# A change to a kernel

A Trainium2 kernel in raw Bass for eight cores. Each change is traced through the code before it is run; then its result is given, and at the end why.

## The inputs

From the reference program:

~~~python
kernel_name = 'mk_adj_preln_d1_adj_r2_ed9cec'
_drawn_inputs = setup_inputs
def setup_inputs(seed: int=0):
    np.random.seed(seed)
    _w = jnp.asarray
    def _rec_inputs():
        import jax
        import jax.numpy as jnp
        _gk = jax.random.key(seed)
        x = -0.0004039 + 1 * jax.random.normal(jax.random.fold_in(_gk, 1), (64, 128, 384), jnp.float32)
        _a = jax.random.bernoulli(jax.random.fold_in(_gk, 2), 0.015625, (64, 128, 128))
        _a = jnp.logical_or(_a, jnp.swapaxes(_a, -1, -2))
        _a = jnp.logical_or(_a, jnp.eye(128, dtype=bool))
        _af = _a.astype(jnp.float32)
        adj = _af
        return (x, adj)
    x, adj = _rec_inputs()
    def _L0_gnn_setup():
        import jax, jax.numpy as jnp
        import numpy as np
        B, S, H, L = (32, 256, 384, 2)
        def _layer_norm(z, a, b, eps=0.001):
            mu = jnp.mean(z, axis=-1, keepdims=True)
            sigma = jnp.std(z, axis=-1, keepdims=True, ddof=1)
            return (z - mu) / (sigma + eps) * a + b
        key = jax.random.key(seed)
        ks = jax.random.split(key, 6)
        hidden_state = jax.random.normal(ks[0], (B, S, H), dtype=jnp.float32)
        adjacency_matrix = (jax.random.uniform(ks[1], (B, S, S)) < 0.2).astype(jnp.float32)
        W_left = 0.05 * jax.random.normal(ks[2], (L, H, H), dtype=jnp.float32)
        W_right = 0.05 * jax.random.normal(ks[3], (L, H, H), dtype=jnp.float32)
        W_lin = 0.05 * jax.random.normal(ks[4], (L, H, H), dtype=jnp.float32)
        b_lin = jnp.zeros((L, H), dtype=jnp.float32)
        ln_a = jnp.ones((L, H), dtype=jnp.float32)
        ln_b = jnp.zeros((L, H), dtype=jnp.float32)
        return {'hidden_state': hidden_state, 'adjacency_matrix': adjacency_matrix, 'W_left': W_left, 'W_right': W_right, 'W_lin': W_lin, 'b_lin': b_lin, 'ln_a': ln_a, 'ln_b': ln_b}
    _L0_gnn_all = _L0_gnn_setup()
    _L0_gnn_in = {k: v for k, v in _L0_gnn_all.items() if k in ('W_left', 'W_right', 'W_lin', 'b_lin', 'ln_a', 'ln_b')}
    del _L0_gnn_all
    return {'x': x, 'adj': adj, 'L0_gnn_W_left': _L0_gnn_in['W_left'], 'L0_gnn_W_right': _L0_gnn_in['W_right'], 'L0_gnn_W_lin': _L0_gnn_in['W_lin'], 'L0_gnn_b_lin': _L0_gnn_in['b_lin'], 'L0_gnn_ln_a': _L0_gnn_in['ln_a'], 'L0_gnn_ln_b': _L0_gnn_in['ln_b']}
def setup_inputs(seed=0):
    import zlib
    import numpy as np
    out = dict(_drawn_inputs(seed))
    spreads = {'L0_gnn_b_lin': (0.0, 0.1), 'L0_gnn_ln_a': (1.0, 0.2), 'L0_gnn_ln_b': (0.0, 0.1)}
    factors = {}
    for name, (base, spread) in spreads.items():
        noise = np.random.default_rng([zlib.crc32(name.encode()), seed]).standard_normal(out[name].shape)
        drawn = base * np.exp(spread * noise) if base else spread * noise
        out[name] = jnp.asarray(drawn.astype(out[name].dtype))
    for name, factor in factors.items():
        out[name] = (out[name] * factor).astype(out[name].dtype)
    return out
~~~

## The kernel

This version passes the check below. Parts that the changes do not touch are left out, as marked.

~~~python
import concourse.bass as bass
from concourse import mybir
from contextlib import ExitStack
def adj_gnn_kernel(nc, x, adj, adj_turned, W_left, W_right, W_lin_turned, b_lin, ln_a, ln_b, out):
    f32 = mybir.dt.float32
    f32r = mybir.dt.float32r
    ALU = mybir.AluOpType
    ACT = mybir.ActivationFunctionType
    BATCHES, S, H = x.shape
    LAYERS = W_left.shape[0]
    GROUP = 4
    GROUPS = BATCHES // GROUP
    TURNS = LAYERS * GROUPS
    LAST = TURNS - 1
    PAIRS = GROUP // 2
    CH = H // 128
    COLS = GROUP * S
    HW = H + 2
    BLOCKS = 2 * CH
    INV_TEMPER = 1.0 / float(H) ** 0.5
    DDOF = (H / (H - 1.0)) ** 0.5
    EPS_LN, EPS_IN, EPS_SUM = 1e-3, 1e-5, 1e-10
    WARM = 9
    HI, LO = 0, 1
    PASSES = ((HI, HI), (HI, LO), (LO, HI))
    WEIGHTS_LAST = ((HI, HI), (LO, HI), (HI, LO))
    LEFT, RIGHT, LIN = range(3)
    WEIGHTS = ((0, LIN), (0, LEFT), (0, RIGHT), (1, LEFT), (1, RIGHT), (1, LIN))
    RAWS = 3
    def layer_of(t):
        return t // GROUPS
    def group_of(t):
        return t % GROUPS
    x_g = x.rearrange("(g b) s h -> g s b h", b=GROUP)
# ... lines 35 to 38 left out
    with ctx:
        def sb(name, shape, dt=f32):
            return ctx.enter_context(nc.sbuf_tensor(name, shape, dt))
        def sem(name):
            return ctx.enter_context(nc.semaphore(name))
        def sems(name, n):
            return [sem(f"{name}{i}") for i in range(n)]
        w_raw = sb("w_raw", [128, RAWS, CH, H])
        w = [sb(f"w{p}", [128, LAYERS, 3, CH, H], f32r) for p in (HI, LO)]
        bias_row = sb("bias_row", [128, LAYERS, H])
        bias_half = [sb(f"bias_half{p}", [128, H], f32r) for p in (HI, LO)]
        mean_of_rows = sb("mean_of_rows", [128, 128], f32r)
        a_row = sb("a_row", [128, H])
# ... lines 52 to 57 left out
        half_pow = sb("half_pow", [128, GROUP])
# ... lines 59 to 69 left out
        hT_full = sb("hT_full", [128, CH, COLS])
# ... lines 71 to 79 left out
        c_mv = sb("c_mv", [128, GROUP, 2])
        c_eps = sb("c_eps", [128, GROUP])
        c_std = sb("c_std", [128, GROUP])
        c_den = sb("c_den", [128, GROUP])
        c_inv = sb("c_inv", [128, GROUP])
        c_shift = sb("c_shift", [128, GROUP])
        bank = ctx.enter_context(nc.psum_tensor("bank", [128, 8, COLS], f32))
        TURN_BANK = 7
        def project_bank(k, first=0, end=GROUP):
            return bank[:, k % 3 + (3 if first else 0), 0:(end - first) * S]
        def blocks_done(t, k, first=0):
            return BLOCKS * (t + first // 2) + k + 1
        def linear_bank(t, b):
            if t == LAST:
                return bank[:, (TURN_BANK, 1, TURN_BANK, 3)[b]]
            return bank[:, 3 + b if t == 0 else 3 + b % 2]
        def units(t):
            return ((0, 2), (2, 3), (3, 4)) if t == LAST else ((0, 2), (2, 4))
        def unit_done(t, b):
            return PAIRS * t + [u + 1 for u, (first, end) in enumerate(units(t)) if first <= b < end][0]
        def score_bank(t, u):
            first, end = units(t)[u]
            return bank[:, (0, 0, 1)[u] if t == LAST else 5 + u, 0:(end - first) * 2 * S]
        LAST_CONTEXT = (2, 6, 4, 5)
        def context_bank(t, b):
            return bank[:, LAST_CONTEXT[b] if t == LAST else 3 + b]
        def x_turn_bank(g, b):
            return bank[:, (TURN_BANK, 0, 1, 2)[b] if g == 0 else TURN_BANK]
        def z_turn_bank(c):
            return bank[:, 4 if c == 1 else TURN_BANK]
# ... lines 110 to 112 left out
        raw_loaded = sems("raw_loaded", len(WEIGHTS))
        bias_loaded = sem("bias_loaded")
        vec_loaded = sem("vec_loaded")
        row_loaded = sem("row_loaded")
# ... lines 117 to 120 left out
        weight_hi = sems("weight_hi", len(WEIGHTS))
        weight_lo = sems("weight_lo", len(WEIGHTS))
# ... lines 123 to 150 left out
        context_mm = sem("context_mm")
        ctx_stats = sem("ctx_stats")
        ctx_moments = sem("ctx_moments")
        ctx_eps = sem("ctx_eps")
        ctx_std = sem("ctx_std")
        ctx_den = sem("ctx_den")
        ctx_inv = sem("ctx_inv")
        ctx_shift = sem("ctx_shift")
        ctx_normed_act = sem("ctx_normed_act")
        ctx_normed_dve = sem("ctx_normed_dve")
# ... lines 161 to 163 left out
        zturn_lo = sem("zturn_lo")
# ... lines 165 to 168 left out
        last_relu = sem("last_relu")
        last_done = sem("last_done")
        block = ctx.enter_context(nc.Block())
        VECS = 16 * 2
        ROWS = 16 * 3
        OUT_PARTS = ((out_done, 1, 0, 0, 2), (out_done, 2, 0, 2, 4), (out_done, 3, 1, 0, 2), (out_done, 4, 1, 2, 3),
                     (out_done, 5, 1, 3, 4))
        @block.sync
        def _(sp):
            def load_raw(n):
                layer, m = WEIGHTS[n]
                sp.dma_start(w_raw[:, n % RAWS], (W_left, W_right, W_lin_turned)[m][layer].rearrange(
                    "(c p) h -> p c h", p=128)).then_inc(raw_loaded[n], 16)
            def load_x0(b):
                sp.dma_start(x_in[0][:, b, :], x_g[0][:, b]).then_inc(x0_loaded[b], 16)
            def load_adj(g):
                sp.dma_start(adjT[:, g], adjT_g[g]).then_inc(adj_loaded[g], 16)
                sp.dma_start(adj_in[:, g], adj_g[g]).then_inc(adj_loaded[g], 16)
            def load_lin0(c):
                sp.dma_start(w_raw[:, 0, c], W_lin_turned[0][c * 128:(c + 1) * 128, :]).then_inc(lin0_loaded[c], 16)
            load_x0(0)
            load_x0(1)
            load_lin0(0)
            load_lin0(1)
            load_x0(2)
            load_lin0(2)
            load_x0(3)
            load_raw(1)
            load_raw(2)
            for b in range(GROUP):
                sp.dma_start(x_in[1][:, b, :], x_g[1][:, b]).then_inc(x1_loaded[b], 16)
                if b == 1:
                    sp.dma_start(bias_row[:, 0], b_lin[0:1, :].to_broadcast([128, H])).then_inc(bias_loaded, 16)
            load_adj(0)
            with nc.allow_non_contiguous_dma("a few hundred words, once"):
                sp.dma_start(a_col[:, :], ln_a[0].rearrange("(c p) -> p c", p=128)).then_inc(vec_loaded, 16)
                sp.dma_start(b_col[:, :], ln_b[0].rearrange("(c p) -> p c", p=128)).then_inc(vec_loaded, 16)
            load_adj(1)
            sp.dma_start(bias_row[:, 1], b_lin[1:2, :].to_broadcast([128, H])).then_inc(row_loaded, 16)
            sp.dma_start(a_row[:, :], ln_a[1:2, :].to_broadcast([128, H])).then_inc(row_loaded, 16)
            sp.dma_start(b_row[:, :], ln_b[1:2, :].to_broadcast([128, H])).then_inc(row_loaded, 16)
            for n in range(RAWS, len(WEIGHTS)):
                if n == RAWS:
                    for c in range(CH):
                        sp.wait_ge(lin0_lo[c], 1)
                else:
                    sp.wait_ge(weight_lo[n - RAWS], 1)
                load_raw(n)
            for done, count, g, first, end in OUT_PARTS:
                sp.wait_ge(done, count)
                sp.dma_start(out_g[g][:, first:end], z[g][:, first:end, :]).then_inc(out_stored, 16)
            sp.wait_ge(out_stored, 16 * len(OUT_PARTS))
        @block.tensor
        def _(pe):
            def warm(products):
                pe.wait_ge(const_ready, 1)
                for _ in range(products):
                    pe.matmul(bank[:, 3, 0:128], ident[:, :], ident[:, :], start=True, stop=True)
            def x_turn(g, b):
                pe.wait_ge(x_normed, GROUP * g + b + 1)
                if g:
                    pe.wait_ge(xturn_lo, GROUP + b if b else 1)
                for c in range(CH):
                    mm = pe.transpose(x_turn_bank(g, b)[:, c * 128:(c + 1) * 128],
                                      z[g][:, b, c * 128:(c + 1) * 128], ident[:, :])
                mm.then_inc(xturn_mm, 1)
# ... lines 235 to 247 left out
            def wait_hT(t, half, b=None):
                g = group_of(t)
                if layer_of(t) == 0:
                    pe.wait_ge((xturn_hi, xturn_lo)[half], GROUP * g + (GROUP if b is None else b + 1))
                else:
                    pe.wait_ge((zturn_hi, zturn_lo)[half], CH * (g + 1))
            def project(t, k, first=0, end=GROUP):
                layer, g = layer_of(t), group_of(t)
                m, c = divmod(k, CH)
                n = WEIGHTS.index((layer, m))
                if t == 0 and k < 3:
                    pe.wait_ge(xturn_lo, k + 2)
                elif first and k < 3:
                    pe.wait_ge(ctx_normed_dve, 2 * (t - 1) + k + 1)
                else:
                    pe.wait_ge(project_lo, blocks_done(t, k, first) - 3)
                i = 0
                for ws, hs in PASSES:
                    if k == 0 and hs == HI and ws == HI:
                        wait_hT(t, HI)
                    if k == 0 and hs == LO:
                        wait_hT(t, LO)
                    if c == 0 and ws == LO:
                        pe.wait_ge(weight_lo[n], 1)
                    if c == 0 and ws == HI and hs == HI:
                        pe.wait_ge(weight_hi[n], 1)
                    for o in range(CH):
                        mm = pe.matmul(project_bank(k, first, end), w[ws][:, layer, m, o, c * 128:(c + 1) * 128],
                                       hT[g][hs][:, o, first * S:end * S], start=(i == 0), stop=(i == 3 * CH - 1))
                        i += 1
                mm.then_inc(project_mm, 1)
            def linear(t, b, turn_within=None):
                layer, g = layer_of(t), group_of(t)
                n = WEIGHTS.index((layer, LIN))
                if t == LAST:
                    if b == 1:
                        pe.wait_ge(project_lo, blocks_done(t, 4))
                    elif b == 2:
                        pe.wait_ge(linear_full, GROUP * t + 1)
                    elif b == 3:
                        pe.wait_ge(project_lo, blocks_done(t, 3, 2))
                elif t > 0:
                    if b < 2:
                        pe.wait_ge(ctx_normed_act, 2 * (t - 1) + b + 1)
                        if b == 1 and layer_of(t - 1) == 0:
                            pe.wait_ge(zturn_full, CH * group_of(t - 1) + 2)
                    else:
                        pe.wait_ge(linear_full, GROUP * t + b - 1)
                own_bias = (t, b) == (LAST, GROUP - 1)
                if own_bias:
                    pe.wait_ge(const_base, 6)
                    pe.wait_ge(bias_hi, 1)
                    pe.wait_ge(bias_lo, 1)
                    for half in (HI, LO):
                        pe.matmul(linear_bank(t, b)[:, 0:H], mean_of_rows[:, :], bias_half[half][:, :],
                                  start=(half == HI), stop=False)
                i = 0
                for hs, ws in WEIGHTS_LAST if t == 0 else PASSES:
                    if i == 2 * CH and turn_within is not None:
                        x_turn(*turn_within)
                    if t == 0 and ws == HI:
                        wait_hT(t, hs, b)
                    if b == 0 and n != 0 and (hs, ws) != (LO, HI):
                        pe.wait_ge((weight_hi, weight_lo)[ws][n], 1)
                    for c in range(CH):
                        mm = pe.matmul(linear_bank(t, b)[:, 0:H], hT[g][hs][:, c, b * S:(b + 1) * S],
                                       w[ws][:, layer, LIN, c, :], start=(i == 0 and not own_bias),
                                       stop=(i == 3 * CH - 1))
                        i += 1
                mm.then_inc(linear_mm, 1)
            def first_linears():
                def product(b, hs, ws, c, start=False, stop=False):
                    return pe.matmul(linear_bank(0, b)[:, 0:H], hT[0][hs][:, c, b * S:(b + 1) * S],
                                     w[ws][:, 0, LIN, c, :], start=start, stop=stop)
                for c in range(CH):
                    pe.wait_ge(weight_hi[0], c + 1)
                    for b in range(2):
                        if c == 0:
# ... lines 326 to 340 left out
            def score_part(t, u, b, c):
                first = units(t)[u][0]
                for i, (hs, ns) in enumerate(PASSES):
                    mm = pe.matmul(score_bank(t, u)[:, (b - first) * 2 * S:(b - first + 1) * 2 * S],
                                   hT[group_of(t)][hs][:, c, b * S:(b + 1) * S],
                                   nT[ns][:, c, b, :, :].rearrange("p m i -> p (m i)"),
                                   start=(c == 0 and i == 0), stop=(c == CH - 1 and i == 2))
                return mm
# ... lines 349 to 375 left out
            def context(t, b):
                if t == LAST:
                    if b == 1:
                        pe.wait_ge(ctx_normed_dve, 2 * (t - 1) + GROUP)
                    else:
                        pe.wait_ge(project_lo, blocks_done(t, (5, 0, 4, 5)[b], b))
                else:
                    if b < 2:
                        pe.wait_ge(linear_full, GROUP * t + (b + 1 if t == 0 else b + 3))
                    else:
                        pe.wait_ge(score_sum, PAIRS * t + b - 1)
                for i, (es, ls) in enumerate(PASSES):
                    if i == 0:
                        pe.wait_ge(exp_hi, unit_done(t, b))
                        pe.wait_ge(linear_hi, GROUP * t + b + 1)
# ... lines 391 to 395 left out
                    mm = pe.matmul(context_bank(t, b)[:, 0:wide], expT[es][:, b, :], h_lin[ls][:, b, 0:wide],
                                   start=(i == 0), stop=(i == 2))
                mm.then_inc(context_mm, 1)
            warm(WARM)
            x_turn(0, 0)
# ... lines 401 to 453 left out
        def _(act):
            def weight(n):
                layer, m = WEIGHTS[n]
                act.wait_ge(raw_loaded[n], 16)
                act.activation(w[HI][:, layer, m], w_raw[:, n % RAWS], ACT.Copy).then_inc(weight_hi[n], 1)
            def first_linear_weight(c):
                act.wait_ge(lin0_loaded[c], 16)
                act.activation(w[HI][:, 0, LIN, c], w_raw[:, 0, c], ACT.Copy).then_inc(weight_hi[0], 1)
            def x_turn(g, b):
                act.wait_ge(xturn_mm, GROUP * g + b + 1)
                act.activation(hT[g][HI][:, :, b * S:(b + 1) * S],
                               x_turn_bank(g, b)[:, 0:H].rearrange("p (c s) -> p c s", c=CH),
                               ACT.Relu).then_inc(xturn_hi, 1)
            def x_normalise(b):
                act.wait_ge(x_shifted, b // 2 + 1)
                act.activation(z[1][:, b, :], x_in[1][:, b, :], ACT.Identity, bias=x_shift[:, b:b + 1],
                               scale=x_rstd[:, 1, b:b + 1]).then_inc(x_normed, 1)
            def z_turn(g, c):
                act.wait_ge(zturn_mm, CH * g + c + 1)
                act.activation(hT[g][HI][:, c, :], z_turn_bank(c), ACT.Relu, bias=b_col[:, c:c + 1],
                               scale=a_col[:, c:c + 1]).then_inc(zturn_hi, 1)
                if g:
                    act.wait_ge(zturn_lo, CH * (g - 1) + c + 1)
                act.activation(hT_full[:, c], z_turn_bank(c), ACT.Relu, bias=b_col[:, c:c + 1],
                               scale=a_col[:, c:c + 1]).then_inc(zturn_full, 1)
            def project(t, k, first=0, end=GROUP):
                m, c = divmod(k, CH)
                act.wait_ge(project_mm, blocks_done(t, k, first))
                act.activation(nT[HI][:, c, first:end, m, :],
                               project_bank(k, first, end).rearrange("p (b i) -> p b i", i=S),
                               ACT.Copy).then_inc(project_hi, 1)
            def linear(t, b):
                act.wait_ge(linear_full, GROUP * t + b + 1)
                act.activation(h_lin[HI][:, b, 0:H], lin_full[:, b, :], ACT.Copy).then_inc(linear_hi, 1)
            def linear_with_bias(t, b):
                act.wait_ge(linear_mm, GROUP * t + b + 1)
                act.activation(h_lin[HI][:, b, 0:H], linear_bank(t, b)[:, 0:H], ACT.Copy).then_inc(linear_hi, 1)
            def exponent(t, u):
                first, end = units(t)[u]
                act.wait_ge(score_sum, PAIRS * t + u + 1)
                act.activation(e_full[:, first:end], u_sum[:, first:end], ACT.Exp,
                               scale=INV_TEMPER).then_inc(score_exp, 1)
            def exponent_high(t, u):
                own = slice(*units(t)[u])
                act.wait_ge(exp_masked, PAIRS * t + u + 1)
                act.activation(expT[HI][:, own, :], em_full[:, own], ACT.Copy).then_inc(exp_hi, 1)
            def normalise(t, b):
                act.wait_ge(ctx_shift, t + 1)
                act.activation(z[group_of(t)][:, b, :], context_bank(t, b)[:, 0:H], ACT.Identity,
                               bias=c_shift[:, b:b + 1], scale=c_inv[:, b:b + 1]).then_inc(ctx_normed_act, 1)
            first_linear_weight(0)
            x_turn(0, 0)
# ... lines 506 to 532 left out
            for t in range(1, LAST):
# ... lines 534 to 554 left out
                exponent_high(t, 1)
                linear(t, 3)
                if t == 1:
                    act.wait_ge(row_loaded, ROWS)
                    act.activation(bias_half[HI][:, :], bias_row[:, LAYERS - 1, :], ACT.Copy).then_inc(bias_hi, 1)
            for k in range(BLOCKS):
                project(LAST, k, 0, 2)
            linear(LAST, 0)
            exponent(LAST, 0)
            linear(LAST, 1)
            exponent_high(LAST, 0)
            linear(LAST, 2)
            for k in range(BLOCKS):
                project(LAST, k, 2, 4)
            exponent(LAST, 1)
            exponent_high(LAST, 1)
            exponent(LAST, 2)
            exponent_high(LAST, 2)
            linear_with_bias(LAST, 3)
        @block.vector
        def _(dve):
            def weight(n):
                layer, m = WEIGHTS[n]
                dve.wait_ge(weight_hi[n], 1)
                dve.tensor_tensor(w[LO][:, layer, m], w_raw[:, n % RAWS], w[HI][:, layer, m].bitcast(f32),
                                  ALU.subtract).then_inc(weight_lo[n], 1)
            def first_linear_weight(c):
                dve.wait_ge(weight_hi[0], c + 1)
                dve.tensor_tensor(w[LO][:, 0, LIN, c], w_raw[:, 0, c], w[HI][:, 0, LIN, c].bitcast(f32),
                                  ALU.subtract).then_inc(lin0_lo[c], 1)
            def x_statistics(g, b):
                if g == 0:
                    dve.wait_ge(x0_loaded[b], 16)
                else:
                    dve.wait_ge(x1_loaded[b], 16)
                dve.bn_stats(x_bn[:, g, b, :], x_in[g][:, b, :]).then_inc(x_stats, 1)
            def x_moment(g, b):
                dve.wait_ge(x_stats, GROUP * g + b + 1)
                dve.bn_aggr(x_mv[:, g, b, :], x_bn[:, g, b, :]).then_inc(x_moments, 1)
            def x_epsilon(g, first, end):
                dve.wait_ge(x_moments, GROUP * g + end)
                dve.tensor_scalar(x_var[:, g, first:end], x_mv[:, g, first:end, 1], EPS_IN, None,
                                  ALU.add).then_inc(x_vareps, 1)
            def x_shift_of(first, end, done):
                own = slice(first, end)
                dve.wait_ge(x_scale, done)
                dve.scalar_tensor_tensor(out=x_shift[:, own], in0=x_mv[:, 1, own, 0], scalar=-1.0,
                                         in1=x_rstd[:, 1, own], op0=ALU.mult, op1=ALU.mult).then_inc(x_shifted, 1)
            def x_normalise(b):
                g = 0
                dve.wait_ge(x_scale, b + 1)
                dve.tensor_scalar(z[g][:, b, :], x_in[g][:, b, :], x_mv[:, g, b, 0:1], x_rstd[:, g, b:b + 1],
                                  ALU.subtract, ALU.mult).then_inc(x_normed, 1)
            def x_turn(g, b):
                dve.wait_ge(xturn_hi, GROUP * g + b + 1)
                own = slice(b * S, (b + 1) * S)
                dve.scalar_tensor_tensor(out=hT[g][LO][:, :, own],
                                         in0=x_turn_bank(g, b)[:, 0:H].rearrange("p (c s) -> p c s", c=CH), scalar=0.0,
                                         in1=hT[g][HI][:, :, own].bitcast(f32), op0=ALU.max,
                                         op1=ALU.subtract).then_inc(xturn_lo, 1)
            def z_turn(g, c):
                dve.wait_ge(zturn_hi, CH * g + c + 1)
                dve.wait_ge(zturn_full, CH * g + c + 1)
                dve.tensor_tensor(hT[g][LO][:, c, :], hT_full[:, c], hT[g][HI][:, c, :].bitcast(f32),
                                  ALU.subtract).then_inc(zturn_lo, 1)
            def project(t, k, first=0, end=GROUP):
                m, c = divmod(k, CH)
                dve.wait_ge(project_hi, blocks_done(t, k, first))
                dve.tensor_tensor(nT[LO][:, c, first:end, m, :],
                                  project_bank(k, first, end).rearrange("p (b i) -> p b i", i=S),
                                  nT[HI][:, c, first:end, m, :].bitcast(f32), ALU.subtract).then_inc(project_lo, 1)
            def linear_sum(t, b):
                dve.wait_ge(linear_mm, GROUP * t + b + 1)
                dve.tensor_tensor(lin_full[:, b, :], linear_bank(t, b)[:, 0:H], bias_row[:, layer_of(t), :],
                                  ALU.add).then_inc(linear_full, 1)
            def linear_low(t, b):
                dve.wait_ge(linear_hi, GROUP * t + b + 1)
                dve.tensor_tensor(h_lin[LO][:, b, 0:H], lin_full[:, b, :], h_lin[HI][:, b, 0:H].bitcast(f32),
                                  ALU.subtract).then_inc(linear_lo, 1)
            def linear_low_with_bias(t, b):
                dve.wait_ge(linear_hi, GROUP * t + b + 1)
                dve.tensor_tensor(h_lin[LO][:, b, 0:H], linear_bank(t, b)[:, 0:H], h_lin[HI][:, b, 0:H].bitcast(f32),
                                  ALU.subtract).then_inc(linear_lo, 1)
            def score_mask(t, u):
                g = group_of(t)
                first, end = units(t)[u]
                dve.wait_ge(score_mm, PAIRS * t + u + 1)
                if u == 0:
                    dve.wait_ge(const_ready, 3)
                    dve.wait_ge(mask_made, 3 * (g + 1))
                side = score_bank(t, u).rearrange("p (b m i) -> p b m i", m=2, i=128)
                dve.copy_predicated(out=side[:, :, 0, :], mask=tri[:, :].bitcast(mybir.dt.uint32).unsqueeze(1)
                                    .to_broadcast([128, end - first, 128]),
                                    data=side[:, :, 1, :]).then_inc(score_merged, 1)
            def score_add(t, u):
                first, end = units(t)[u]
                side = score_bank(t, u).rearrange("p (b m i) -> p b m i", m=2, i=128)
                dve.wait_ge(score_merged, PAIRS * t + u + 1)
                dve.tensor_tensor(u_sum[:, first:end], side[:, :, 0, :], mask[:, group_of(t), first:end],
                                  ALU.mult).then_inc(score_sum, 1)
            def exponent_mask(t, u):
                own = slice(*units(t)[u])
                dve.wait_ge(score_exp, PAIRS * t + u + 1)
                dve.tensor_tensor(em_full[:, own], e_full[:, own], adjT[:, group_of(t), own, :],
                                  ALU.mult).then_inc(exp_masked, 1)
            def exponent_low(t, u):
                own = slice(*units(t)[u])
                dve.wait_ge(exp_hi, PAIRS * t + u + 1)
                dve.tensor_tensor(expT[LO][:, own, :], em_full[:, own], expT[HI][:, own, :].bitcast(f32),
                                  ALU.subtract).then_inc(exp_lo, 1)
            def context_stats(t, b):
                dve.wait_ge(context_mm, GROUP * t + b + 1)
                dve.bn_stats(c_bn[:, b, :], context_bank(t, b)[:, 0:H]).then_inc(ctx_stats, 1)
            def context_moments(t, first, end):
                dve.wait_ge(context_mm, GROUP * t + end)
                if t == LAST:
                    for b in range(first, end):
                        dve.tensor_scalar(c_eps[:, b:b + 1], context_bank(t, b)[:, H:H + 1], EPS_SUM, EPS_LN,
                                          ALU.add, ALU.mult).then_inc(ctx_eps, 1)
                else:
                    dve.tensor_scalar(c_eps[:, first:end], bank[:, 3 + first:3 + end, H], EPS_SUM, EPS_LN,
                                      ALU.add, ALU.mult).then_inc(ctx_eps, end - first)
                dve.wait_ge(ctx_stats, GROUP * t + end)
                for b in range(first, end):
                    dve.bn_aggr(c_mv[:, b, :], c_bn[:, b, :]).then_inc(ctx_moments, 1)
            def context_scale(t, first, end, done):
                own = slice(first, end)
                dve.wait_ge(ctx_std, done)
                dve.wait_ge(ctx_eps, GROUP * t + end)
                dve.scalar_tensor_tensor(out=c_den[:, own], in0=c_std[:, own], scalar=DDOF, in1=c_eps[:, own],
                                         op0=ALU.mult, op1=ALU.add).then_inc(ctx_den, 1)
                dve.wait_ge(ctx_den, done)
                dve.reciprocal(c_inv[:, own], c_den[:, own]).then_inc(ctx_inv, 1)
            def context_shift(t, first, end, done):
                own = slice(first, end)
                dve.wait_ge(ctx_inv, done)
                dve.scalar_tensor_tensor(out=c_shift[:, own], in0=c_mv[:, own, 0], scalar=-1.0, in1=c_inv[:, own],
                                         op0=ALU.mult, op1=ALU.mult).then_inc(ctx_shift, 1)
            def normalise(t, b):
                dve.wait_ge(ctx_inv, t + 1)
                dve.tensor_scalar(z[group_of(t)][:, b, :], context_bank(t, b)[:, 0:H], c_mv[:, b, 0:1],
                                  c_inv[:, b:b + 1], ALU.subtract, ALU.mult).then_inc(ctx_normed_dve, 1)
            def scaled_before(t, b):
                return 2 * t + (GROUP - 2 if t == LAST else 0) + b
            def scale(t, b):
                dve.wait_ge(ctx_moments, GROUP * t + b + 1)
                dve.scalar_tensor_tensor(out=z[group_of(t)][:, b, :], in0=context_bank(t, b)[:, 0:H],
                                         scalar=c_mv[:, b, 0:1], in1=a_row[:, :], op0=ALU.subtract,
                                         op1=ALU.mult).then_inc(ctx_normed_dve, 1)
            def shift(t, b, done):
                dve.wait_ge(ctx_inv, done)
                dve.wait_ge(ctx_normed_dve, scaled_before(t, b) + 1)
                dve.scalar_tensor_tensor(out=z[group_of(t)][:, b, :], in0=z[group_of(t)][:, b, :],
                                         scalar=c_inv[:, b:b + 1], in1=b_row[:, :], op0=ALU.mult,
                                         op1=ALU.add).then_inc(out_shifted_dve, 1)
            def residual(t, first, end):
                g = group_of(t)
                dve.wait_ge(out_shifted_dve, GROUP * g + end)
                own = slice(first, end)
                dve.scalar_tensor_tensor(out=z[g][:, own, :], in0=z[g][:, own, :], scalar=0.0, in1=x_in[g][:, own, :],
                                         op0=ALU.max, op1=ALU.add).then_inc(out_done, 1)
            for b in range(2):
                x_statistics(0, b)
# ... lines 718 to 778 left out
            for t in range(1, LAST):
# ... lines 780 to 816 left out
                linear_low(t, 2)
                linear_low(t, 3)
                if t == 1:
                    dve.wait_ge(row_loaded, ROWS)
                    dve.wait_ge(bias_hi, 1)
                    dve.tensor_tensor(bias_half[LO][:, :], bias_row[:, LAYERS - 1, :],
                                      bias_half[HI][:, :].bitcast(f32), ALU.subtract).then_inc(bias_lo, 1)
            t = LAST
            project(t, 0, 0, 2)
            project(t, 1, 0, 2)
            context_stats(t - 1, 0)
            context_stats(t - 1, 1)
            context_moments(t - 1, 0, 2)
            project(t, 2, 0, 2)
            scale(t - 1, 0)
            scale(t - 1, 1)
            project(t, 3, 0, 2)
            context_scale(t - 1, 0, 2, 3)
            context_stats(t - 1, 2)
            context_stats(t - 1, 3)
            context_moments(t - 1, 2, 4)
            project(t, 4, 0, 2)
            shift(t - 1, 0, 3)
            scale(t - 1, 2)
            project(t, 5, 0, 2)
            scale(t - 1, 3)
            context_scale(t - 1, 2, 4, 4)
            shift(t - 1, 1, 3)
            linear_sum(t, 0)
            residual(t - 1, 0, 2)
            shift(t - 1, 2, 4)
            score_mask(t, 0)
            score_add(t, 0)
            linear_sum(t, 1)
            linear_low(t, 0)
            exponent_mask(t, 0)
            linear_low(t, 1)
            exponent_low(t, 0)
            linear_sum(t, 2)
            project(t, 0, 2, 4)
            linear_low(t, 2)
            shift(t - 1, 3, 4)
            project(t, 1, 2, 4)
            residual(t - 1, 2, 4)
            context_stats(t, 0)
            context_stats(t, 1)
            context_moments(t, 0, 2)
            project(t, 2, 2, 4)
            scale(t, 0)
            project(t, 3, 2, 4)
            scale(t, 1)
            context_scale(t, 0, 2, 5)
            project(t, 4, 2, 4)
            shift(t, 0, 5)
            project(t, 5, 2, 4)
            shift(t, 1, 5)
            residual(t, 0, 2)
            for u in (1, 2):
                score_mask(t, u)
                score_add(t, u)
                exponent_mask(t, u)
                exponent_low(t, u)
            linear_low_with_bias(t, 3)
            context_stats(t, 2)
            context_moments(t, 2, 3)
            scale(t, 2)
            context_stats(t, 3)
            context_moments(t, 3, 4)
            context_scale(t, 2, 3, 6)
            shift(t, 2, 6)
            scale(t, 3)
            residual(t, 2, 3)
            context_scale(t, 3, 4, 7)
            shift(t, 3, 7)
            residual(t, 3, 4)
        @block.gpsimd
        def _(pool):
            def setup():
                pool.memset(ident[:, :], 0.0).then_inc(const_base, 1)
                pool.wait_ge(const_base, 1)
                pool.affine_select(out=ident[:, :], in_=ident[:, :], compare_op=ALU.not_equal, fill=1.0,
                                   base=0, pattern=[[-1, 128]], channel_multiplier=1).then_inc(const_ready, 1)
                pool.memset(h_lin[HI][:, :, H:HW].bitcast(f32), 0.0).then_inc(const_base, 1)
                pool.memset(tri[:, :], 1.0).then_inc(const_base, 1)
                pool.memset(half_pow[:, :], 0.5).then_inc(const_base, 1)
                pool.memset(neg_half_pow[:, :], -0.5).then_inc(const_base, 1)
                pool.memset(mean_of_rows[:, :].bitcast(f32), 1.0 / 128).then_inc(const_base, 1)
                pool.wait_ge(const_base, 6)
                pool.memset(h_lin[HI][:, :, H:H + 1].bitcast(f32), 1.0).then_inc(const_ready, 1)
                pool.affine_select(out=tri[:, :], in_=tri[:, :], compare_op=ALU.is_ge, fill=0.0,
                                   base=-1, pattern=[[1, 128]], channel_multiplier=-1).then_inc(const_ready, 1)
            def first_linear_weight(c):
                pool.wait_ge(weight_hi[0], c + 1)
                pool.tensor_tensor(w[LO][:, 0, LIN, c], w_raw[:, 0, c], w[HI][:, 0, LIN, c].bitcast(f32),
                                   ALU.subtract).then_inc(lin0_lo[c], 1)
            def x_power(g, first, end, done):
                pool.wait_ge(x_vareps, done)
                pool.tensor_tensor(x_rstd[:, g, first:end], x_var[:, g, first:end],
                                   neg_half_pow[:, first:end], ALU.pow).then_inc(x_scale, 1)
            def context_std(t, first, end):
                pool.wait_ge(ctx_moments, GROUP * t + end)
                pool.tensor_tensor(c_std[:, first:end], c_mv[:, first:end, 1], half_pow[:, first:end],
                                   ALU.pow).then_inc(ctx_std, 1)
            def masks(g):
                pool.wait_ge(adj_loaded[g], 32)
                pool.affine_select(out=mask[:, g], in_=adjT[:, g], compare_op=ALU.is_ge, fill=0.0, base=0,
                                   pattern=[[0, GROUP], [-1, 128]], channel_multiplier=1).then_inc(mask_made, 1)
                if g:
                    pool.wait_ge(mask_made, 3 * g)
                pool.affine_select(out=mask_part[:, :, :], in_=adj_in[:, g], compare_op=ALU.is_ge, fill=0.0, base=-1,
                                   pattern=[[0, GROUP], [1, 128]], channel_multiplier=-1).then_inc(mask_made, 1)
                pool.wait_ge(mask_made, 3 * g + 2)
                pool.tensor_tensor(mask[:, g], mask[:, g], mask_part[:, :, :], ALU.add).then_inc(mask_made, 1)
            setup()
            x_power(0, 0, 1, 1)
            x_power(0, 1, 2, 2)
            first_linear_weight(1)
            x_power(0, 2, 3, 3)
            x_power(0, 3, 4, 4)
            x_power(1, 0, 2, 5)
            x_power(1, 2, 4, 6)
            masks(0)
            masks(1)
            for t in range(LAST - 1):
                context_std(t, 0, GROUP)
            context_std(LAST - 1, 0, 2)
            context_std(LAST - 1, 2, 4)
            context_std(LAST, 0, 2)
            context_std(LAST, 2, 3)
            context_std(LAST, 3, 4)
CORES = 8
_INS = ["x", "adj", "adj_turned", "L0_gnn_W_left", "L0_gnn_W_right", "L0_gnn_W_lin_turned", "L0_gnn_b_lin",
        "L0_gnn_ln_a", "L0_gnn_ln_b"]
_BY_BATCH = ("x", "adj", "adj_turned")
_OUT = ((64 // CORES, 128, 384), "float32")
def kernel(**inputs):
# ... lines 953 to 958 left out
    for name in _INS:
# ... lines 960 to 962 left out
        for core in range(CORES):
            arrays[core][f"in_{name}_dram"] = shares[core]
        args.append(nc.dram_tensor(f"in_{name}_dram", shares[0].shape, _mybir.dt.from_np(a.dtype),
                                   kind="ExternalInput").ap())
    args.append(nc.dram_tensor("out_0_dram", _OUT[0], _mybir.dt.from_np(_np.dtype(_OUT[1])), kind="ExternalOutput").ap())
# ... lines 968 to 971 left out
~~~

## The check

Each version is built for the chip and then run in the instruction-level simulator with its race detector on. The run must end, and the outputs must be finite and agree with the reference within bounds. A version can fail by a data race, a semaphore race, a deadlock, NaN or inf, wrong values, a read of memory that it has not written, or a refusal by the build. The simulator fills memory that was never written with NaN and refuses most reads of bytes that still belong to an earlier tile.

## Change 1, to the kernel above

~~~diff
--- before.py
+++ after.py
@@ -17,6 +17,7 @@
     COLS = GROUP * S
     HW = H + 2
     BLOCKS = 2 * CH
+    CENTRED = LAYERS - 1
     INV_TEMPER = 1.0 / float(H) ** 0.5
     DDOF = (H / (H - 1.0)) ** 0.5
     EPS_LN, EPS_IN, EPS_SUM = 1e-3, 1e-5, 1e-10
@@ -83,6 +84,13 @@
         c_den = sb("c_den", [128, GROUP])
         c_inv = sb("c_inv", [128, GROUP])
         c_shift = sb("c_shift", [128, GROUP])
+        c_square = sb("c_square", [128, GROUPS, GROUP])
+        c_root = sb("c_root", [128, GROUPS, GROUP])
+        w_bn = sb("w_bn", [128, CH, 6])
+        w_mv = sb("w_mv", [128, CH, 2])
+        w_neg = sb("w_neg", [128, CH])
+        bias_bn = sb("bias_bn", [128, 6])
+        bias_mv = sb("bias_mv", [128, 2])
         bank = ctx.enter_context(nc.psum_tensor("bank", [128, 8, COLS], f32))
         TURN_BANK = 7
         def project_bank(k, first=0, end=GROUP):
@@ -153,6 +161,13 @@
         ctx_moments = sem("ctx_moments")
         ctx_eps = sem("ctx_eps")
         ctx_std = sem("ctx_std")
+        ctx_square = sem("ctx_square")
+        centre_stats = sem("centre_stats")
+        centre_moments = sem("centre_moments")
+        centre_ready = sem("centre_ready")
+        bias_stats = sem("bias_stats")
+        bias_moments = sem("bias_moments")
+        bias_centred = sem("bias_centred")
         ctx_den = sem("ctx_den")
         ctx_inv = sem("ctx_inv")
         ctx_shift = sem("ctx_shift")
@@ -169,6 +184,8 @@
         last_relu = sem("last_relu")
         last_done = sem("last_done")
         block = ctx.enter_context(nc.Block())
+        def parts(n):
+            return CH if WEIGHTS[n] == (CENTRED, LIN) else 1
         VECS = 16 * 2
         ROWS = 16 * 3
         OUT_PARTS = ((out_done, 1, 0, 0, 2), (out_done, 2, 0, 2, 4), (out_done, 3, 1, 0, 2), (out_done, 4, 1, 2, 3),
@@ -308,7 +325,7 @@
                     if t == 0 and ws == HI:
                         wait_hT(t, hs, b)
                     if b == 0 and n != 0 and (hs, ws) != (LO, HI):
-                        pe.wait_ge((weight_hi, weight_lo)[ws][n], 1)
+                        pe.wait_ge((weight_hi, weight_lo)[ws][n], parts(n))
                     for c in range(CH):
                         mm = pe.matmul(linear_bank(t, b)[:, 0:H], hT[g][hs][:, c, b * S:(b + 1) * S],
                                        w[ws][:, layer, LIN, c, :], start=(i == 0 and not own_bias),
@@ -384,7 +401,7 @@
                         pe.wait_ge(linear_full, GROUP * t + (b + 1 if t == 0 else b + 3))
                     else:
                         pe.wait_ge(score_sum, PAIRS * t + b - 1)
-                for i, (es, ls) in enumerate(PASSES):
+                for i, (es, ls) in enumerate(WEIGHTS_LAST if (t, b) == (LAST, GROUP - 1) else PASSES):
                     if i == 0:
                         pe.wait_ge(exp_hi, unit_done(t, b))
                         pe.wait_ge(linear_hi, GROUP * t + b + 1)
@@ -455,6 +472,12 @@
             def weight(n):
                 layer, m = WEIGHTS[n]
                 act.wait_ge(raw_loaded[n], 16)
+                if (layer, m) == (CENTRED, LIN):
+                    act.wait_ge(centre_ready, 1)
+                    for c in range(CH):
+                        act.activation(w[HI][:, layer, m, c], w_raw[:, n % RAWS, c], ACT.Identity,
+                                       bias=w_neg[:, c:c + 1]).then_inc(weight_hi[n], 1)
+                    return
                 act.activation(w[HI][:, layer, m], w_raw[:, n % RAWS], ACT.Copy).then_inc(weight_hi[n], 1)
             def first_linear_weight(c):
                 act.wait_ge(lin0_loaded[c], 16)
@@ -488,6 +511,15 @@
             def linear_with_bias(t, b):
                 act.wait_ge(linear_mm, GROUP * t + b + 1)
                 act.activation(h_lin[HI][:, b, 0:H], linear_bank(t, b)[:, 0:H], ACT.Copy).then_inc(linear_hi, 1)
+            def context_square(t, b):
+                if t == LAST:
+                    act.wait_ge(ctx_square, b + 1)
+                else:
+                    act.wait_ge(zturn_lo, CH * GROUPS)
+                act.wait_ge(context_mm, GROUP * t + b + 1)
+                squares = hT_full.rearrange("p c s -> p (c s)")[:, b * H:(b + 1) * H]
+                act.activation(squares, context_bank(t, b)[:, 0:H], ACT.Square, scale=(H - 1.0) ** -0.5,
+                               accum_out=c_square[:, group_of(t), b:b + 1]).then_inc(ctx_square, 1)
             def exponent(t, u):
                 first, end = units(t)[u]
                 act.wait_ge(score_sum, PAIRS * t + u + 1)
@@ -555,10 +587,13 @@
                 exponent_high(t, 1)
                 linear(t, 3)
                 if t == 1:
-                    act.wait_ge(row_loaded, ROWS)
+                    act.wait_ge(bias_centred, 1)
                     act.activation(bias_half[HI][:, :], bias_row[:, LAYERS - 1, :], ACT.Copy).then_inc(bias_hi, 1)
             for k in range(BLOCKS):
                 project(LAST, k, 0, 2)
+                if k in (1, 3):
+                    context_square(LAST - 1, k - 1)
+                    context_square(LAST - 1, k)
             linear(LAST, 0)
             exponent(LAST, 0)
             linear(LAST, 1)
@@ -566,18 +601,47 @@
             linear(LAST, 2)
             for k in range(BLOCKS):
                 project(LAST, k, 2, 4)
+                if k == 1:
+                    context_square(LAST, 0)
+                    context_square(LAST, 1)
             exponent(LAST, 1)
             exponent_high(LAST, 1)
             exponent(LAST, 2)
             exponent_high(LAST, 2)
             linear_with_bias(LAST, 3)
+            context_square(LAST, 2)
+            context_square(LAST, 3)
         @block.vector
         def _(dve):
             def weight(n):
                 layer, m = WEIGHTS[n]
+                if (layer, m) == (CENTRED, LIN):
+                    for c in range(CH):
+                        dve.wait_ge(weight_hi[n], c + 1)
+                        dve.scalar_tensor_tensor(out=w[LO][:, layer, m, c], in0=w_raw[:, n % RAWS, c],
+                                                 scalar=w_neg[:, c:c + 1], in1=w[HI][:, layer, m, c].bitcast(f32),
+                                                 op0=ALU.add, op1=ALU.subtract).then_inc(weight_lo[n], 1)
+                    return
                 dve.wait_ge(weight_hi[n], 1)
                 dve.tensor_tensor(w[LO][:, layer, m], w_raw[:, n % RAWS], w[HI][:, layer, m].bitcast(f32),
                                   ALU.subtract).then_inc(weight_lo[n], 1)
+            def weight_centre(n):
+                dve.wait_ge(raw_loaded[n], 16)
+                for c in range(CH):
+                    dve.bn_stats(w_bn[:, c, :], w_raw[:, n % RAWS, c]).then_inc(centre_stats, 1)
+                for c in range(CH):
+                    dve.wait_ge(centre_stats, c + 1)
+                    dve.bn_aggr(w_mv[:, c, :], w_bn[:, c, :]).then_inc(centre_moments, 1)
+                dve.wait_ge(centre_moments, CH)
+                dve.tensor_scalar(w_neg[:, :], w_mv[:, :, 0], -1.0, None, ALU.mult).then_inc(centre_ready, 1)
+            def bias_centre():
+                own = bias_row[:, CENTRED, :]
+                dve.wait_ge(row_loaded, ROWS)
+                dve.bn_stats(bias_bn[:, :], own).then_inc(bias_stats, 1)
+                dve.wait_ge(bias_stats, 1)
+                dve.bn_aggr(bias_mv[:, :], bias_bn[:, :]).then_inc(bias_moments, 1)
+                dve.wait_ge(bias_moments, 1)
+                dve.tensor_scalar(own, own, bias_mv[:, 0:1], None, ALU.subtract).then_inc(bias_centred, 1)
             def first_linear_weight(c):
                 dve.wait_ge(weight_hi[0], c + 1)
                 dve.tensor_tensor(w[LO][:, 0, LIN, c], w_raw[:, 0, c], w[HI][:, 0, LIN, c].bitcast(f32),
@@ -665,7 +729,7 @@
             def context_stats(t, b):
                 dve.wait_ge(context_mm, GROUP * t + b + 1)
                 dve.bn_stats(c_bn[:, b, :], context_bank(t, b)[:, 0:H]).then_inc(ctx_stats, 1)
-            def context_moments(t, first, end):
+            def context_epsilon(t, first, end):
                 dve.wait_ge(context_mm, GROUP * t + end)
                 if t == LAST:
                     for b in range(first, end):
@@ -674,6 +738,8 @@
                 else:
                     dve.tensor_scalar(c_eps[:, first:end], bank[:, 3 + first:3 + end, H], EPS_SUM, EPS_LN,
                                       ALU.add, ALU.mult).then_inc(ctx_eps, end - first)
+            def context_moments(t, first, end):
+                context_epsilon(t, first, end)
                 dve.wait_ge(ctx_stats, GROUP * t + end)
                 for b in range(first, end):
                     dve.bn_aggr(c_mv[:, b, :], c_bn[:, b, :]).then_inc(ctx_moments, 1)
@@ -681,8 +747,12 @@
                 own = slice(first, end)
                 dve.wait_ge(ctx_std, done)
                 dve.wait_ge(ctx_eps, GROUP * t + end)
-                dve.scalar_tensor_tensor(out=c_den[:, own], in0=c_std[:, own], scalar=DDOF, in1=c_eps[:, own],
-                                         op0=ALU.mult, op1=ALU.add).then_inc(ctx_den, 1)
+                if layer_of(t) == CENTRED:
+                    dve.tensor_tensor(c_den[:, own], c_root[:, group_of(t), own], c_eps[:, own],
+                                      ALU.add).then_inc(ctx_den, 1)
+                else:
+                    dve.scalar_tensor_tensor(out=c_den[:, own], in0=c_std[:, own], scalar=DDOF,
+                                             in1=c_eps[:, own], op0=ALU.mult, op1=ALU.add).then_inc(ctx_den, 1)
                 dve.wait_ge(ctx_den, done)
                 dve.reciprocal(c_inv[:, own], c_den[:, own]).then_inc(ctx_inv, 1)
             def context_shift(t, first, end, done):
@@ -697,10 +767,9 @@
             def scaled_before(t, b):
                 return 2 * t + (GROUP - 2 if t == LAST else 0) + b
             def scale(t, b):
-                dve.wait_ge(ctx_moments, GROUP * t + b + 1)
-                dve.scalar_tensor_tensor(out=z[group_of(t)][:, b, :], in0=context_bank(t, b)[:, 0:H],
-                                         scalar=c_mv[:, b, 0:1], in1=a_row[:, :], op0=ALU.subtract,
-                                         op1=ALU.mult).then_inc(ctx_normed_dve, 1)
+                dve.wait_ge(context_mm, GROUP * t + b + 1)
+                dve.tensor_tensor(z[group_of(t)][:, b, :], context_bank(t, b)[:, 0:H], a_row[:, :],
+                                  ALU.mult).then_inc(ctx_normed_dve, 1)
             def shift(t, b, done):
                 dve.wait_ge(ctx_inv, done)
                 dve.wait_ge(ctx_normed_dve, scaled_before(t, b) + 1)
@@ -817,74 +886,70 @@
                 linear_low(t, 2)
                 linear_low(t, 3)
                 if t == 1:
-                    dve.wait_ge(row_loaded, ROWS)
+                    bias_centre()
+                    weight_centre(len(WEIGHTS) - 1)
                     dve.wait_ge(bias_hi, 1)
                     dve.tensor_tensor(bias_half[LO][:, :], bias_row[:, LAYERS - 1, :],
                                       bias_half[HI][:, :].bitcast(f32), ALU.subtract).then_inc(bias_lo, 1)
             t = LAST
             project(t, 0, 0, 2)
             project(t, 1, 0, 2)
-            context_stats(t - 1, 0)
-            context_stats(t - 1, 1)
-            context_moments(t - 1, 0, 2)
-            project(t, 2, 0, 2)
+            context_epsilon(t - 1, 0, 2)
             scale(t - 1, 0)
             scale(t - 1, 1)
+            project(t, 2, 0, 2)
+            context_scale(t - 1, 0, 2, 3)
+            shift(t - 1, 0, 3)
             project(t, 3, 0, 2)
-            context_scale(t - 1, 0, 2, 3)
-            context_stats(t - 1, 2)
-            context_stats(t - 1, 3)
-            context_moments(t - 1, 2, 4)
+            shift(t - 1, 1, 3)
+            context_epsilon(t - 1, 2, 4)
+            scale(t - 1, 2)
             project(t, 4, 0, 2)
-            shift(t - 1, 0, 3)
-            scale(t - 1, 2)
+            scale(t - 1, 3)
+            residual(t - 1, 0, 2)
             project(t, 5, 0, 2)
-            scale(t - 1, 3)
             context_scale(t - 1, 2, 4, 4)
-            shift(t - 1, 1, 3)
+            shift(t - 1, 2, 4)
             linear_sum(t, 0)
-            residual(t - 1, 0, 2)
-            shift(t - 1, 2, 4)
+            shift(t - 1, 3, 4)
             score_mask(t, 0)
             score_add(t, 0)
+            linear_low(t, 0)
             linear_sum(t, 1)
-            linear_low(t, 0)
             exponent_mask(t, 0)
+            residual(t - 1, 2, 4)
+            exponent_low(t, 0)
             linear_low(t, 1)
-            exponent_low(t, 0)
             linear_sum(t, 2)
             project(t, 0, 2, 4)
             linear_low(t, 2)
-            shift(t - 1, 3, 4)
             project(t, 1, 2, 4)
-            residual(t - 1, 2, 4)
-            context_stats(t, 0)
-            context_stats(t, 1)
-            context_moments(t, 0, 2)
+            context_epsilon(t, 0, 2)
+            scale(t, 0)
+            scale(t, 1)
             project(t, 2, 2, 4)
-            scale(t, 0)
             project(t, 3, 2, 4)
-            scale(t, 1)
             context_scale(t, 0, 2, 5)
+            shift(t, 0, 5)
             project(t, 4, 2, 4)
-            shift(t, 0, 5)
+            shift(t, 1, 5)
             project(t, 5, 2, 4)
-            shift(t, 1, 5)
+            score_mask(t, 1)
+            score_add(t, 1)
             residual(t, 0, 2)
-            for u in (1, 2):
-                score_mask(t, u)
-                score_add(t, u)
-                exponent_mask(t, u)
-                exponent_low(t, u)
+            exponent_mask(t, 1)
+            score_mask(t, 2)
+            score_add(t, 2)
+            exponent_low(t, 1)
+            exponent_mask(t, 2)
+            exponent_low(t, 2)
             linear_low_with_bias(t, 3)
-            context_stats(t, 2)
-            context_moments(t, 2, 3)
+            context_epsilon(t, 2, 3)
             scale(t, 2)
-            context_stats(t, 3)
-            context_moments(t, 3, 4)
+            context_epsilon(t, 3, 4)
             context_scale(t, 2, 3, 6)
+            scale(t, 3)
             shift(t, 2, 6)
-            scale(t, 3)
             residual(t, 2, 3)
             context_scale(t, 3, 4, 7)
             shift(t, 3, 7)
@@ -914,6 +979,11 @@
                 pool.tensor_tensor(x_rstd[:, g, first:end], x_var[:, g, first:end],
                                    neg_half_pow[:, first:end], ALU.pow).then_inc(x_scale, 1)
             def context_std(t, first, end):
+                if layer_of(t) == CENTRED:
+                    pool.wait_ge(ctx_square, GROUP * group_of(t) + end)
+                    pool.tensor_tensor(c_root[:, group_of(t), first:end], c_square[:, group_of(t), first:end],
+                                       half_pow[:, first:end], ALU.pow).then_inc(ctx_std, 1)
+                    return
                 pool.wait_ge(ctx_moments, GROUP * t + end)
                 pool.tensor_tensor(c_std[:, first:end], c_mv[:, first:end, 1], half_pow[:, first:end],
                                    ALU.pow).then_inc(ctx_std, 1)
~~~

### Trace

1. The diff, hunk by hunk.
 - `CENTRED = LAYERS - 1` = 1.
 - SBUF: `c_square`, `c_root` [128,2,4]; `w_bn`, `w_mv`, `w_neg`, `bias_bn`, `bias_mv`; about 200 bytes per partition.
 - Semaphores: `ctx_square`, `centre_*`, `bias_*`; `parts(n)`.
 - PE: `linear` waits for `parts(n)` on weight 5; `context(LAST,3)` takes its passes in `WEIGHTS_LAST` order.
 - ACT: three-part `weight(5)`; `context_square` into `hT_full` and `c_square`; `bias_hi` behind `bias_centred`.
 - DVE: three-part `weight(5)`, `weight_centre`, `bias_centre`, `context_epsilon` split off, `scale` without the mean, `context_scale` from `c_root`, last turn reordered.
 - Pool: `context_std` takes the root of `c_square` for layer 1.

2. Numbers. Eight batches per core give GROUPS = 2, TURNS = 4, LAST = 3. Turns 2 and 3 are layer 1, so the centred branches apply to exactly those turns.

3. The arithmetic. Does dropping the mean keep the norm? `w_raw[:, n % RAWS, c]` holds an input feature per partition and 384 outputs on the free axis. Adding `w_neg`, minus the row mean, makes each projected row have zero mean; the bias row is centred likewise. A weighted sum of zero-mean rows has mean zero. `scale=(H - 1.0) ** -0.5` under Square gives the sum of x²/383, the ddof=1 variance, and its root plus `c_eps` is the denominator. DDOF is rightly absent there. `scale` then multiplies by `a_row`, and `shift` by `c_inv` plus `b_row`. The values agree up to rounding.

4. Bias. Does `linear_sum(2, b)` read the centred row? `bias_centre` runs at the end of the t=1 turn. ACT waits `bias_centred` ≥ 1 and then raises `bias_hi`; DVE waits `bias_hi` ≥ 1 before going on. The in-place write has thus landed before DVE's t=2 sums. The stats chain has a wait at each link: `bias_stats`, `bias_moments`.

5. Weight 5, slot 5 % 3 = 2. `weight_centre(5)` waits `raw_loaded[5]` ≥ 16, takes three stats, three aggregates, then `w_neg`, then `centre_ready`. ACT waits that and raises `weight_hi[5]` to 1, 2, 3. DVE's low part waits c+1 each time, so `w_neg` is visible to it through ACT. PE waits `parts(5)` = 3 on both halves. The other waits on `weight_lo` name only weights 1 and 2 in the raw loads and weights 1 to 4 in `project`. No later load reuses the slot.
 Could ACT or DVE reach `weight(5)` before `weight_centre`? Those calls lie in the left-out loop lines. If either stood inside turn 1 ahead of the new block, it would hang. No printed line shows this, so the question stays a residual risk.

6. `ctx_square` counts. Turn 2 raises it to 1..4, turn 3 to 5..8. Pool waits 2, 4, 6, 7, 8 for its five calls. `ctx_std` goes 1, 2 in layer 0 and then 3..7, as `context_scale` asks (3, 4, 5, 6, 7). `ctx_eps` stands at 8 after two turns, then 10, 12, 14, 15, 16; the waits are 10, 12, 14, 15, 16. `ctx_den` and `ctx_inv` follow the same order.
 The removed `ctx_moments` and `ctx_stats` increments of layer 1 had as printed waiters only the old `scale`, the old layer-1 `context_std` and `context_moments`, all gone for these turns.

7. `hT_full` as scratch. It is 3·512 = 1536 = 4·384 columns, so slice b·384 fits. The last reader of its old bytes is DVE's `z_turn(1, c)`, and `zturn_lo` ≥ 6 covers it. The second use of slice b waits `ctx_square` ≥ b+1.

8. PE writes over banks that ACT now also reads. Turn-2 contexts are in banks 3..6. `project(3,0,2,4)` and `project(3,1,2,4)` write banks 3 and 4 behind `ctx_normed_dve` 5 and 6, which cover DVE only. Before them, `project(3,5,0,2)` waited `project_lo` ≥ 21, which needs ACT's `project_hi` for k=2, issued after squares 0 and 1 on a strict FIFO engine. Bank 5: square (2,2) stands after ACT's k=3. `linear(3,1)` waits `project_lo` ≥ 23, needing ACT's k=4; whether PE issues it before `project(3,2,2,4)` is in left-out lines, though DVE's `linear_sum(t, 2)` before its second projections points that way. Bank 6: `context(3,1)` waits `exp_hi` ≥ 7, raised by ACT after square (2,3). Turn 3's banks 2, 6, 4 and 5 are not written again.

9. ACT and DVE on one bank. `context_square(2,0)` and DVE's `context_epsilon(2,0,2)` and `scale(2,0)` all wait only `context_mm`, so both engines may read banks 3 and 4 together. The Trainium skill's PSUM page counts two reading engines on one bank and quadrant as a collision on silicon. It is a real hardware hazard. Neither side writes these bytes, so it is no write-read or write-write race; whether the detector also counts read against read is not shown. This is the weightiest open point.

10. Deadlock in the last turn. ACT stops after second-half k=1 for `context_mm` 13 and 14. The old DVE stopped at the same place, with `project_lo` at 26, and PE needs no more than that to get there. The inputs `exp_hi`, `exp_lo` and both `linear_lo` are produced earlier on ACT and DVE. DVE's `exponent_low(t, 0)` needs `exponent_high`, which follows ACT's `linear(LAST, 1)`, fed by `linear_sum(t, 1)` above it. `score_mask(t, 2)` now precedes `exponent_low(t, 1)`; this hangs only if PE puts `context(3,2)` ahead of unit 2's scores, which is not printed.

11. `shift` and `residual`. `scaled_before` gives 4..7 and 8..11, matching the scale order. `residual(2,0,2)` follows shifts 0 and 1, and `residual(2,2,4)` follows shifts 2 and 3. The `out_done` order still matches `OUT_PARTS`.

12. `context(LAST,3)` pass order. The three products are the same, with start on the first. The half-specific waits are in left-out lines; if keyed to `es` and `ls`, as in `project`, the order is free. The last product may be narrower than HW, yet the PSUM page says the last flag has no effect.

13. Operands. Square with `accum_out` reads PSUM and writes SBUF; Pool touches SBUF only; each DVE instruction has at most one PSUM tensor. `c_root` is written by Pool before `ctx_std`, and `c_square` by ACT before `ctx_square`.

14. Weighing. No printed line gives a certain failure. The riskiest new access is ACT's read of the context banks beside DVE and before PE's reuse; the reuse is closed for banks 3 and 4 by `project_lo` and for bank 6 by `exp_hi`, while the read-read overlap remains a lesser chance of a bank conflict. Behind it come the unseen place of `weight(5)` and PE's score order. The forecast is a pass, with moderate confidence.

Verdict before the run: it passes the check (chance of passing: 64 in 100).

### Result

The version failed with a data race.

~~~text
PsumBankConflict: PSUM bank conflict (core 0): DVE READ(bank) and the earlier Activation READ(bank) both use PSUM bank 3, partitions 0-31, and nothing orders them: the earlier instruction is Activation instruction #84 and engine DVE is only synchronized with Activation instructions through #83.
Prior Instruction I-1157 : ACT Activation wait:S[context_mm]>=9 out=[dt.float32@hT_full_set:[[1536, 128], [1, 384]], dt.float32@c_square_set:[[8, 128], [1, 1]]] in=[dt.float32@bank_set+1536:[[4096, 128], [1, 384]], 0, 0.0510976130307596, 0] func=ActivationFunctionType.Square  update:S[ctx_square]++1
Current Instruction I-1546 : DVE TensorScalarPtr out=[dt.float32@c_eps_set:[[4, 128], [1, 2]]] in=[dt.float32@bank_set+1920:[[4096, 128], [512, 2]], 0.0000000001, 0.001] op0=AluOpType.add reverse0=False op1=AluOpType.mult reverse1=False apply_transpose=False is_tensor_scalar_addr=False is_scalar_tensor_tensor=False is_tensor_tensor_scan=False negate_second_output=False  update:S[ctx_eps]+=2
  Fi
~~~

## Trying a fix

Step 9 found it: `context_epsilon(2, 0, 2)` (I-1546) reads bank 3 beside `context_square(2, 0)` (I-1157); DVE is synchronized through Activation #83, not #84. One `ctx_square` wait in `context_epsilon` serves all five layer-1 calls and the `scale` calls behind them. The message is cut after its instructions.

~~~diff
--- before.py
+++ after.py
@@ -731,4 +731,6 @@
                 dve.bn_stats(c_bn[:, b, :], context_bank(t, b)[:, 0:H]).then_inc(ctx_stats, 1)
             def context_epsilon(t, first, end):
+                if layer_of(t) == CENTRED:
+                    dve.wait_ge(ctx_square, GROUP * group_of(t) + end)
                 dve.wait_ge(context_mm, GROUP * t + end)
                 if t == LAST:
~~~

The waits are for 2, 4, 6, 7 and 8, the counts Pool already uses. Each square follows an ACT projection or copy that needs nothing from behind the new DVE wait, so no cycle appears in printed lines. `ctx_normed_dve` now also covers the squares before PE rewrites banks 3 to 6. Hidden risks remain: PE's order of `context(3, 2)` and unit 2's scores, and the narrower last product of `context(LAST, 3)`. They weigh less than the closed fault. Chance of passing: 85 in 100.

The patched version passed the check.

The patched version passed, which confirms the order of square before epsilon and `scale` in the simulator; it was not run on a chip. The patch cures the fault. It gives up the overlap of ACT's squares with DVE's reads, and `scale(2, 0)` now also waits for batch 1's square in bank 4. `scale` has no wait of its own on `ctx_square` and relies on the epsilon call printed before it; a wait in `scale` alone would leave the epsilon reads, which come first, unordered.

## Why change 1 failed

The deciding rule is in the PSUM page of the Trainium skill, and the detector applies it: two engines may not access one bank and quadrant at once, reads included. Before the change DVE alone read the last two turns' contexts (`context_stats`, `context_moments`, `scale`), so no second engine competed.

A chip could return wrong data if the two reads overlap: the page measured ScalarE-read with VectorE-read raising `PSUM_COLLISION`, with wrong data. This kernel on a chip: not run.

The trace in hindsight. Step 9 called the pair "a real hardware hazard", then set it aside: "Neither side writes these bytes, so it is no write-read or write-write race". It left open whether the detector counts read against read, although the PSUM page it cites includes reads against reads. Looking for a semaphore between the two reads would have shown none: both wait for `context_mm`, the turn-2 square's other wait, `zturn_lo`, which step 9's "all wait only `context_mm`" passes over, is on older DVE work, and DVE's nearest ACT wait, `project_hi` for k = 1, precedes the square. Step 14 then ranked the overlap as "a lesser chance".

Step 9 also stopped at banks 3 and 4 of turn 2. `context_square(LAST, 0)` and `context_square(LAST, 1)` against `context_epsilon(t, 0, 2)` have the same shape in banks 2 and 6, and batches 2 and 3 of both turns follow it; the patched version's waits cover them.

The residual doubts of step 5 about `weight(5)` and of step 10 about score order did not show up in the patched version, whose patch leaves those lines alone.

To carry over. When a change gives a second engine an access to a PSUM bank and quadrant that another engine already reads or writes, look for waits, direct or in a chain, that order the two accesses themselves; a shared wait on the matmul that filled the bank orders neither, and read against read counts as a conflict.
